# A change to a kernel

A Trainium2 kernel in raw Bass. Each change is traced through the code before it is run; then its result is given, and at the end why.

## The inputs

The reference program's inputs, by name, type and shape:

~~~text
x: float32 [6250, 96]
src: int32 [200000]
dst: int32 [200000]
edge_attr_96: float32 [200000, 96]
L0_gnn_W: float32 [96, 96]
L0_gnn_att_src: float32 [96]
L0_gnn_att_dst: float32 [96]
L0_gnn_bias: float32 [96]
L1_gnn_W_pre: float32 [96, 96]
L1_gnn_b_pre: float32 [96]
L1_gnn_W1: float32 [96, 96]
L1_gnn_b1: float32 [96]
L1_gnn_W2: float32 [96, 96]
L1_gnn_b2: float32 [96]
~~~

## The kernel

This version passes the check below. Parts that the changes do not touch are left out, as marked.

~~~python
from contextlib import ExitStack
import concourse.bass as bass
from concourse import mybir
FP32 = mybir.dt.float32
INT32 = mybir.dt.int32
INT16 = mybir.dt.int16
BF16 = mybir.dt.bfloat16
ALU = mybir.AluOpType
ACT = mybir.ActivationFunctionType
AX = mybir.AxisListType
P = 128
TILES = 8
SLOTS = 5
RING = 3
WIN = 72
SLIM = 40
SLIM_ROUNDS = 19
FAR = 2.0 ** 50
# ... lines 19 to 21 left out
CB = 4
BOOKED = 5
# ... lines 24 to 26 left out
def gnn(nc, x, src, dst, edge_attr, w0, att_src, att_dst, bias0, w_pre, b_pre, w1, b1, w2, b2, out):
    N, D = x.shape
    E = src.shape[0]
    GE = P * TILES
    GROUPS = -(-E // GE)
    ROUNDS = (GROUPS - 1) // SLOTS
    LAST = GROUPS - 1
    LAST_E = E - LAST * GE
    LAST_T = next(t for t in range(1, TILES + 1) if LAST_E % t == 0 and LAST_E // t <= P)
    assert LAST == ROUNDS * SLOTS and LAST_T == TILES // 2
    D1 = D + 1
    D2 = D + 2
# ... lines 39 to 41 left out
    assert LAST_N <= P and CHUNKS % RING == 1
    FULL = N // P
    NP = CHUNKS * CN
    assert NP >= N + WIN
# ... lines 46 to 49 left out
    assert SLIM_G <= TG <= P and 1 < SLIM_ROUNDS < ROUNDS and EVEN < TG - 1
    MB = 3
    MN = MB * P
    MCHUNKS = -(-(FULL + 1 - CB) // MB)
    REST_B = FULL + 1 - MCHUNKS * MB
    assert REST_B == CB == 4
# ... lines 56 to 58 left out
    assert 0 < LAST_P < N - FULL * P
    STORED = 16 * (MCHUNKS + 5)
    DUE = 16
    assert MCHUNKS < DUE
# ... lines 63 to 65 left out
    with ctx:
        def sb(name, shape, dt=FP32):
            return ctx.enter_context(nc.sbuf_tensor(name, shape, dt))
        def sem(name):
            return ctx.enter_context(nc.semaphore(name))
        def sems(name, n):
            return [sem(f"{name}{i}") for i in range(n)]
        table0 = nc.dram_tensor("table0", (N, D2), FP32, kind="Internal").ap()
        table1 = nc.dram_tensor("table1", (N, D), FP32, kind="Internal").ap()
        iota = sb("iota", [P, NP], mybir.dt.int16)
        node = sb("node", [P, 2 * NP])
# ... lines 77 to 86 stand in the diff
        other = sb("other", [P, TILES * WIN])
        score = sb("score", [P, TILES * WIN])
        top = sb("top", [P, WIN])
        top_col = sb("top_col", [WIN, 1])
# ... lines 91 to 96 left out
        onehot_x = sb("onehot_x", [P, TILES * WIN])
        no_node = sb("no_node", [P, TILES], INT32)
        far_dst = sb("far_dst", [P, SLOTS, TILES])
# ... lines 100 to 119 left out
        rows_next = hot[:, :, :, :].rearrange("p s i e -> p (s i e)").bitcast(FP32)[:, 0:SLOTS * TILES * D2]\
# ... lines 121 to 133 left out
        dsts = attr[0:TG, :, :].rearrange("p s n -> p (s n)")[:, 0:2 * GE].bitcast(INT32)\
# ... lines 135 to 154 left out
        ERA = 8
# ... lines 156 to 167 left out
        src_all = node[:, at_src:at_src16].bitcast(INT32)
        src16 = node[:, at_src16:at_got].bitcast(INT16).rearrange("p (r e) -> p r e", r=3)
        got = node[:, at_got:at_got + BOOKED * D].rearrange("p (u d) -> p u d", d=D)
        pair = ctx.enter_context(nc.psum_tensor("pair", [P, 2, 512], FP32))
# ... lines 172 to 178 left out
        s_last = sem("s_last")
# ... lines 180 to 211 left out
        m_g = sem("m_g")
        m_st = sem("m_st")
# ... lines 214 to 225 left out
        class Edge:
            def __init__(self, n):
                self.src = sems(f"e{n}_src", SLOTS)
                self.dst = sems(f"e{n}_dst", SLOTS)
                self.attr = sems(f"e{n}_attr", SLOTS)
                self.rows = sems(f"e{n}_rows", SLOTS)
                self.free = sem(f"e{n}_free")
                self.pad = sem(f"e{n}_pad")
# ... lines 234 to 255 left out
        g_src = sem("g_src")
        g_go = sem("g_go")
# ... lines 258 to 261 left out
        e0, e1 = Edge(0), Edge(1)
# ... lines 263 to 265 left out
        e0_far = sem("e0_far")
# ... lines 267 to 283 left out
        p_dst1 = pair.rearrange("p h n -> p (h n)")[:, TILES * D:TILES * D + TILES]
        assert SLOTS <= 5 and MN + WIN <= 512
        def place0(u, it):
            return rows_next[:, u, :] if second(it) else rows[:, u, :]
        def rows0(u, it):
            return place0(u, it).rearrange("p (j d) -> p j d", j=TILES)
# ... lines 290 to 293 left out
        def wide(t, w, n=TILES):
            return t[:, 0:n * w].rearrange("p (j n) -> p j n", j=n)
        def over_tiles(t, w, n=TILES):
            return t[:, None, :].broadcast_to([P, n, w])
        def over_window(t, w, n=TILES):
            return t[:, 0:n, None].broadcast_to([P, n, w])
# ... lines 300 to 305 left out
        def first(it):
            return isinstance(it, int) and it == 0
        def second(it):
            return isinstance(it, int) and it == 1
        def x_here(eng, c):
            for i, (a, b) in enumerate(parts):
                if a <= c < b:
                    eng.wait_ge(s_x[i], 16)
            if c == CHUNKS - 1:
                eng.wait_ge(s_x[-1], 16)
        def groups(eng, body, after_round=None, alone=0):
            def one(it, w, then):
                for u in range(SLOTS):
                    body(it * SLOTS + u, it, u, (w,) * (SLOTS - u) + (then,) * (u + 1))
                if after_round:
                    after_round(it)
            for it in range(alone):
                one(it, SLIM, SLIM)
            with eng.Fori(alone, SLIM_ROUNDS - 1) as it:
                one(it, SLIM, SLIM)
            one(SLIM_ROUNDS - 1, SLIM, WIN)
            with eng.Fori(SLIM_ROUNDS, ROUNDS - 1) as it:
                one(it, WIN, WIN)
            one(ROUNDS - 1, WIN, WIN)
            return body(LAST, ROUNDS, 0, (WIN,))
        def named(it, u, ws):
            return f"{u}_{ws[0]}_{isinstance(it, int)}_{it is ROUNDS}_{first(it)}_{second(it)}"
        due_regs = {}
        def due_chunks(eng, k):
            return eng.value_load(due_tab[0:1, bass.ds(k, 1)], min_val=0, max_val=(MCHUNKS + 1) * DUE)
        def due(eng, k, body, packed=None):
            if packed is None:
                packed = due_chunks(eng, k)
            with eng.If((packed & (DUE - 1)) > 0):
                if eng not in due_regs:
                    due_regs[eng] = eng.alloc_register("due"), eng.alloc_register("chunk")
                n_reg, chunk_reg = due_regs[eng]
                eng.reg_alu(n_reg, packed, DUE - 1, ALU.bitwise_and)
                eng.reg_alu(chunk_reg, packed, DUE.bit_length() - 1, ALU.logical_shift_right)
                with eng.Fori(0, eng.snap(n_reg, min_val=0, max_val=MCHUNKS)):
                    body(eng.snap(chunk_reg, min_val=0, max_val=MCHUNKS - 1))
                    eng.reg_add(chunk_reg, chunk_reg, 1)
        def rest(eng, body, last, packed=None):
            due(eng, ROUNDS, body, packed)
            last(MCHUNKS)
# ... lines 351 to 353 left out
            return bass.ds(c * MN, blocks * P)
        def every_chunk(*stages):
            for t in range(-max(lead for lead, _ in stages), CHUNKS):
                for lead, body in stages:
# ... lines 358 to 363 stand in the diff
            return u < BOOKED and it is not ROUNDS and not first(it)
        def loaded1(it, u):
            if u >= BOOKED:
                return 16 * (it + 1)
            return 32 * ROUNDS if it is ROUNDS else 32 * it + 16
        def gathered1(it, u):
            if u >= BOOKED:
                return 16 * TILES * (it + 1)
            if it is ROUNDS:
                return 16 * ((TILES - 1) * (ROUNDS - 1) + TILES + LAST_T)
            return 16 * ((TILES - 1) * it + TILES)
        def fetching(it):
            return it is not ROUNDS and it is not ROUNDS - 1
# ... lines 377 to 380 left out
        class Steps:
            def __init__(self, eng, s, base, most):
                self.eng, self.s, self.base, self.n, self.most = eng, s, base, 0, most
            def step(self, ins):
                self.n += 1
                assert self.n <= self.most
                ins.then_inc(self.s, 1)
            def wait(self, n=None):
                self.eng.wait_ge(self.s, self.base + (n or self.n))
            def link(self, ins):
                self.step(ins)
                self.wait()
            def done(self):
                assert self.n == self.most
# ... lines 395 to 421 stand in the diff
            sp.dma_start(w2s[:, :], w2).then_inc(s_w, 16)
            sp.dma_start(b1s[:, :], b1.rearrange("(d a) -> d a", a=1)).then_inc(s_w, 16)
            sp.dma_start(b2s[:, :], b2.rearrange("(d a) -> d a", a=1)).then_inc(s_w, 16)
            sp.dma_start(w0x[D:D1, 0:D], bias0.rearrange("(a d) -> a d", a=1)).then_inc(s_w, 16)
            sp.wait_ge(s_fill, 2)
            sp.dma_start(acc[D:D1, :].rearrange("o (a b) -> o a b", b=P), ones[0:NP // P, :]).then_inc(s_w, 16)
            sp.dma_start(src_last[0:LAST_E // LAST_T, :], src[LAST * GE:E].rearrange("(p j) -> p j", j=LAST_T))\
                .then_inc(s_last, 16)
            def store_table():
                with sp.Fori(0, CHUNKS - 1) as c:
                    sp.wait_ge(a_row, c + 1)
                    sp.dma_start(table0[bass.ds(c * CN, CN), :].rearrange("(b p) d -> p b d", p=P),
# ... lines 434 to 468 stand in the diff
                sp.dma_start(attr[:, u, (TILES - 1) * D:TILES * D], edge_attr[bass.ds(g * GE + cut, P), :])\
# ... lines 470 to 480 stand in the diff
            def store_end(dram, stored):
                for a, b in ((0, LAST_P), (LAST_P, N - FULL * P)):
                    sp.dma_start(dram[FULL * P + a:FULL * P + b, :], by_block(rowt[:, 0, :])[a:b, REST_B - 1, :])\
                        .then_inc(stored, 16)
            def load_table(c):
                a, b = PIECE[c], PIECE[c + 1]
                full = min(b, FULL)
                landed = h_in[min(c, ERA - 2)]
                sp.dma_start(h32[:, a:full, :], table1[a * P:full * P, :].rearrange("(a p) d -> p a d", p=P))\
# ... lines 490 to 518 stand in the diff
            store_end(out, f_st)
        @block.gpsimd
        def _(pool):
            pool.memset(ident[:, :], 0.0).then_inc(s_const, 1)
            pool.wait_ge(s_const, 1)
            pool.affine_select(out=ident[:, :], in_=ident[:, :], compare_op=ALU.not_equal, fill=1.0,
                               base=0, pattern=[[-1, P]], channel_multiplier=1).then_inc(s_const, 1)
            pool.iota(group_no[:, :], pattern=[[SLIM_G, 2]], base=1, channel_multiplier=1)
            pool.iota(chunk_end[:, :], pattern=[[MN, MCHUNKS]], base=MN, channel_multiplier=0)
            pool.iota(steps_i[:, 0, :], pattern=[[SLIM, MAXW]], base=SLIM, channel_multiplier=0)
            pool.iota(steps_i[:, 1, :], pattern=[[WIN, MAXW]], base=WIN, channel_multiplier=0).then_inc(s_const, 1)
# ... lines 530 to 571 stand in the diff
                for a, b in ((0, EVEN), (EVEN, n)):
                    act.dma_start(dsts[a:b, k, :],
                                  dst[(k * SLIM_G + a) * GE:(k * SLIM_G + b) * GE].rearrange("(p e) -> p e", e=GE))\
                        .then_inc(s_dsts, 16)
            tail = E - LAST * GE
            rep = 64
            assert (GE - tail) % rep == 0 and tail >= rep
            act.dma_start(dsts[TG - 1:TG, 1, 0:tail], dst[LAST * GE:E].rearrange("(p e) -> p e", p=1))\
                .then_inc(s_dsts, 16)
            act.dma_start(dsts[TG - 1:TG, 1, tail:GE].rearrange("p (a b) -> p a b", b=rep),
                          dst[E - rep:E].rearrange("(p a b) -> p a b", p=1, a=1)
                          .broadcast_to([1, (GE - tail) // rep, rep])).then_inc(s_dsts, 16)
# ... lines 584 to 587 left out
            for c in range(1, CHUNKS):
                last = act.activation(iota[:, columns(c)], iota[:, 0:CN], ACT.Copy, bias=float(c * CN))
            last.then_inc(s_const, 1)
            def turned(c, u, r):
                act.wait_ge(a_t, c + 1)
                act.activation(acc[0:D, columns(c)], bank[6][0:D, :], ACT.Copy).then_inc(a_tc, 1)
            def columns0(c, u, r):
                act.wait_ge(a_col, c + 1)
                act.activation(adst[:, columns(c)], bank[u][:, :], ACT.Copy)
                act.activation(zcol[:, u, :], bank[3 + u][:, :], ACT.Copy, scale=SLOPE).then_inc(a_colc, 1)
            act.sem_inc(a_tc, 1)
            every_chunk((1, turned), (0, columns0))
            act_lo = [act.alloc_register(f"window{u}") for u in range(SLOTS)]
            def away(g, it, u, w):
# ... lines 602 to 609 stand in the diff
                                          scale=FAR, bias=far_dst[:, u, j:j + 1])
                last.then_inc(t0.away, 1)
            def given(g, it, u, w):
                lo = act.snap(act_lo[u], min_val=0, max_val=N - 1)
                act.wait_ge(t0.shift, g + 1)
                act.activation(p_dst[:, 0:w], adst[:, bass.ds(lo, w)], ACT.Copy)
                if first(it):
                    act.wait_ge(e0_score, g + 1)
                else:
                    act.wait_ge(e0.rows[u], gathered(g, it))
                act.activation(p_src, rows0(u, it)[:, :, D1], ACT.Copy).then_inc(t0.given, 1)
            def weights(g, it, u, ws):
                w = ws[0]
                if g is not LAST and u > 0:
                    away(g + 1, it + (u + 1) // SLOTS, (u + 1) % SLOTS, ws[1])
                act.wait_ge(t0.shift, g + 2)
                act.activation(p_slope(w, tiles_of(g)), by_half(score[:, :], w, tiles_of(g)), ACT.Copy, scale=SLOPE).then_inc(t0.slope, 1)
                act.wait_ge(t0.newp, g + 1)
                act.activation(p_newp[:, 0:w], newp[:, 0:w], ACT.Copy).then_inc(t0.newpb, 1)
                if g is not LAST:
                    if u < SLOTS - 1:
                        given(g + 1, it, u + 1, ws[1])
                    else:
                        given(g + 1, it + 1, 0, ws[1])
# ... lines 634 to 636 left out
                further = act.value_load(win_tab[0:1, 1, bass.ds(g, 1)], min_val=0, max_val=MAXW)
                with act.If(further > 0):
                    before = act.value_load(win_tab[0:1, 2, bass.ds(g, 1)], min_val=0, max_val=GROUPS * MAXW)
                    with act.Fori(0, further) as k:
                        act.wait_ge(tx.score, before + k + 1)
                        act.activation(fade_x[:, 0:w], drop[:, 0:w], ACT.Exp)
                        act.activation(onehot_x[:, 0:TILES * w], score[:, 0:TILES * w], ACT.Exp).then_inc(tx.w, 1)
                if u == SLOTS - 1 and it is not ROUNDS - 1:
                    away(g + 2, it + 1, 1, ws[2])
# ... lines 646 to 649 left out
            def middle(c, blocks=MB):
                table_for(ACT.Tanh, 0)
                act.wait_ge(m_rden, c + 1)
                for b in range(blocks):
                    last = act.activation(rowu[:, 0, b * D:(b + 1) * D], p_node[:, b * D1:b * D1 + D], ACT.Tanh,
                                          scale=rden[:, 0, b:b + 1])
# ... lines 656 to 662 left out
                act.activation(colw[0:D, 0, 0:blocks * P], p_node2[0:D, 0:blocks * P], ACT.Copy).then_inc(m_colw, 1)
                act.wait_ge(m_colw, c + 1)
                act.activation(acc[0:D, nodes(c, blocks)], colw[0:D, 0, 0:blocks * P], ACT.Copy).then_inc(m_acc, 1)
                table_for(ACT.Gelu, 2)
                act.wait_ge(m_h, c + 1)
                act.wait_ge(m_st, 16 * (c + 1))
                act.activation(rowt[:, 0, 0:blocks * D], p_node2[:, 0:blocks * D], ACT.Gelu).then_inc(m_g, 1)
                act.wait_ge(m_g, c + 1)
# ... lines 671 to 677 left out
            def middle_last(c):
                table_for(ACT.Tanh, 0)
                for k, (a, b) in enumerate(HALVES):
                    act.wait_ge(m_rden, c + 1 + k)
                    for i in range(a, b):
                        last = act.activation(rowu[:, 0, i * D:(i + 1) * D],
                                              p_half[k][:, (i - a) * D1:(i - a) * D1 + D], ACT.Tanh,
                                              scale=rden[:, 0, i:i + 1])
# ... lines 686 to 689 left out
                for k, (a, b) in enumerate(HALVES):
                    act.wait_ge(m_x1t, c + 1 + k)
                    act.activation(colw[0:D, 0, cols((a, b))], p_half[k][0:D, 0:HALF * P], ACT.Copy).then_inc(m_colw, 1)
                table_for(ACT.Gelu, 2)
                for k, (a, b) in enumerate(HALVES):
                    act.wait_ge(m_h, c + 1 + k)
                    if k == 0:
                        act.wait_ge(m_st, 16 * (c + 1))
                    act.activation(rowt[:, 0, a * D:b * D], p_half2[k][:, 0:HALF * D], ACT.Gelu).then_inc(m_g, 1)
                act.wait_ge(m_g, c + 2)
                store_third(table1, m_st)
                act.wait_ge(m_colw, c + 2)
                act.activation(acc[0:D, nodes(c, REST_B)], colw[0:D, 0, 0:REST_B * P], ACT.Copy).then_inc(m_acc, 1)
                act.activation(x1[:, bass.ds(c * MB, REST_B), 0:D], by_block(xs[:, 0, :]), ACT.Copy)
            act.sem_inc(t0.w, 1)
            act.sem_inc(m_st, 16)
            act.sem_inc(f_st, 16)
            act.sem_inc(t0.shift, 1)
# ... lines 708 to 714 left out
            groups(act, weights, middle_due, alone=2)
# ... lines 716 to 730 left out
            def final_last(c):
# ... lines 732 to 740 left out
                table_for(ACT.Sqrt, 1)
                act.wait_ge(f_st, 16 * (c + 1))
                act.wait_ge(f_var, c + 2)
                act.activation(var[:, 1, 0:REST_B], var[:, 0, 0:REST_B], ACT.Sqrt).then_inc(f_dev, 1)
# ... lines 745 to 757 stand in the diff
                    .then_inc(g_src16, 1)
            def ahead(g, it, u, ws):
                if first(it):
                    if u == 0:
                        shorten_src(it)
                    for c in MARKED[u]:
                        act.wait_ge(h_in[min(c, ERA - 2)], 16 if c < ERA - 2 else 48)
                        act.activation(tab[:, piece(c), 0, :], h32[:, piece(c), :], ACT.Copy).then_inc(h_hi, 1)
                        act.wait_ge(h_rest, c + 1)
                        act.activation(tab[:, piece(c), 1, :], h32[:, piece(c), :], ACT.Copy).then_inc(h_mid, 1)
                if g is not LAST:
# ... lines 769 to 773 left out
            act.sem_inc(e1_msg, 1)
            act.sem_inc(g_src16, 1)
            act.wait_ge(h_zero, 1)
            feed(0, 0, 0)
            groups(act, ahead, final_due, alone=1)
# ... lines 779 to 781 left out
        def _(pe):
# ... lines 783 to 819 left out
            pe.matmul(p_acc0, zeros[:, 0:D1], zeros[:, 0:WIN], start=True, stop=True).then_inc(e0.acc, 1)
# ... lines 821 to 831 left out
            def attend(g, it, u, ws):
                w = ws[0]
                further = pe.value_load(win_tab[0:1, 1, bass.ds(g, 1)], min_val=0, max_val=MAXW)
                with pe.If(further > 0):
                    before = pe.value_load(win_tab[0:1, 2, bass.ds(g, 1)], min_val=0, max_val=GROUPS * MAXW)
                    with pe.Fori(0, further) as k:
                        spread_top(tx, before + k + 1, w)
                        pe.wait_ge(tx.w, before + k + 1)
                        window_sum(px_acc0, onehot_x[:, :], it, u, range(TILES), w).then_inc(x0_acc, 1)
                        pe.wait_ge(x0_v, (before + k + 1) * 11)
                pe.wait_ge(t0.w, g + 2)
                pe.wait_ge(e0.free, g + SLOTS)
                if g is LAST:
                    window_sum(p_acc0, onehot[:, u, :], it, u, range(LAST_T), w, LAST_T).then_inc(e0.acc, 1)
# ... lines 846 to 850 left out
                window_sum(p_acc0, onehot[:, u, :], it, u, range(TILES // 2, TILES), w).then_inc(e0.acc, 1)
# ... lines 852 to 893 left out
            pe.wait_ge(m_g, MCHUNKS + 2)
            pe.matmul(p_acc1, zeros[:, 0:D], zeros[:, 0:WIN], start=True, stop=True).then_inc(e1.acc, 1)
# ... lines 896 to 923 left out
            def gather_sum(g, it, u, ws):
# ... lines 925 to 927 left out
                elif it is ROUNDS - 1 and u == SLOTS - 1:
                    pe.wait_ge(g_out, (ROUNDS - 1) * 2 + 1)
# ... lines 930 to 932 left out
                pe.wait_ge(e1.free, g + SLOTS)
# ... lines 934 to 947 left out
            pe.wait_ge(e1.free, GROUPS + SLOTS)
# ... lines 949 to 966 left out
        def _(v):
            v.sem_inc(e0.free, SLOTS - 1)
            v.sem_inc(e1.free, SLOTS - 1)
            v.sem_inc(a_peak, RING)
# ... lines 971 to 996 left out
            def rows_made(c, u, r):
                x_here(v, c)
                chunk = x1[:, bass.ds(c * CB, CB), :]
                v.tensor_tensor(by_block(rowu[:, u, :]), chunk[:, :, 0:D],
                                w0src[:, None, :].broadcast_to([P, CB, D]), ALU.mult).then_inc(a_v, 1)
# ... lines 1002 to 1004 left out
            def score_column(u):
                v.wait_ge(e0.rows[u], 16 * TILES)
# ... lines 1007 to 1009 left out
                v.tensor_reduce(rows0(u, 0)[:, :, D1], spare, AX.X, ALU.add).then_inc(e0_score, 1)
            def spans():
# ... lines 1012 to 1020 left out
                v.tensor_tensor(begun[:, :, :], low[:, None, :].broadcast_to([TG, MCHUNKS, 2]),
                                chunk_end[:, :, None].broadcast_to([TG, MCHUNKS, 2]), ALU.is_lt).then_inc(s_v, 1)
# ... lines 1023 to 1042 left out
            def due_made():
# ... lines 1044 to 1047 left out
                v.tensor_tensor(ready[:, :, :], since[:, None, :].broadcast_to([1, ROUNDS, MCHUNKS]),
                                iota[0:1, SLOTS - 1:GROUPS - 1:SLOTS][:, :, None].broadcast_to([1, ROUNDS, MCHUNKS]),
                                ALU.is_le).then_inc(s_v, 1)
                v.memset(ready_n[:, 0:1], 0.0)
                v.memset(ready_n[:, ROUNDS + 1:ROUNDS + 2], float(MCHUNKS))
                v.wait_ge(s_v, 7)
                v.tensor_reduce(ready_n[:, 1:ROUNDS + 1], ready[:, :, :], AX.X, ALU.add).then_inc(s_v, 1)
                v.wait_ge(s_v, 8)
                v.scalar_tensor_tensor(due_tab[:, :], ready_n[:, 0:ROUNDS + 1], DUE - 1.0, ready_n[:, 1:ROUNDS + 2],
# ... lines 1057 to 1070 left out
            def load_window(g):
                return v.value_load(win_tab[0:1, 0, bass.ds(g, 1)], min_val=0, max_val=(MAXW + 1) << BITS)
# ... lines 1073 to 1079 left out
            def window(u, name):
                if u == 0:
                    windows["before"] = v.snap(prev_reg, min_val=0, max_val=N - 1)
                    windows["now"] = v.snap(now_reg, min_val=0, max_val=(MAXW + 1) << BITS)
                now = windows["now"]
                lo_reg, further_reg = v.alloc_register(f"lo_{name}"), v.alloc_register(f"further_{name}")
                v.reg_alu(lo_reg, now, (1 << BITS) - 1, ALU.bitwise_and)
                v.reg_alu(further_reg, now, BITS, ALU.logical_shift_right)
                lo = v.snap(lo_reg, True, min_val=0, max_val=N - 1)
# ... lines 1089 to 1095 stand in the diff
            def largest(t, w, n=TILES):
                v.tensor_reduce(top[:, 0:w], other[:, 0:n * w].rearrange("p (j n) -> p n j", j=n), AX.X, ALU.max)\
                    .then_inc(t.top, 1)
            def shift(st, lo, w):
                st.step(v.tensor_tensor(wide(score, w), wide(other, w), over_tiles(adst[:, bass.ds(lo, w)], w), ALU.add))
            def top_node(st, t, n, w):
                v.wait_ge(t.topt, n)
                st.link(v.tensor_reduce(top_col[0:w, :], p_top[0:w, :], AX.X, ALU.max))
                v.tensor_scalar(top_diag[0:w, 0:w], ident[0:w, 0:w], top_col[0:w, 0:1], None, ALU.mult)\
                    .then_inc(t.diag, 1)
            def candidate(st, t, n, here, w):
                v.wait_ge(t.topb, n)
                st.link(v.tensor_tensor(cand[:, 0:w], p_topb[:, 0:w], adst[:, here], ALU.add))
                st.link(v.scalar_tensor_tensor(cand[:, 0:w], cand[:, 0:w], SLOPE, cand[:, 0:w], ALU.mult, ALU.max))
            STEPS0 = 8
            STEPSX = 11
            def attend(g, it, u, ws):
                w = ws[0]
                lo, further, prev = window(u, "0_" + named(it, u, ws))
                st = Steps(v, e0.v, g * STEPS0, STEPS0)
                v.wait_ge(t0.away, g + 1)
                v.wait_ge(t0.given, g + 1)
                here = bass.ds(lo, w)
                n = tiles_of(g)
                st.link(v.scalar_tensor_tensor(wide(other, w, n), wide(onehot[:, u, :], w, n), -1.0,
                                               over_window(p_src, w, n), ALU.mult, ALU.add))
                largest(t0, w, n)
                after = None if g is LAST else load_window(g + 1)
                v.wait_ge(t0.w, g + 1)
                v.tensor_tensor(wide(score, w, n), wide(other, w, n), over_tiles(p_dst[:, 0:w], w, n), ALU.add)\
                    .then_inc(t0.shift, 1)
                if first(it) and u < SLOTS - 1:
# ... lines 1128 to 1131 left out
                candidate(st, t0, g + 1, here, w)
                v.tensor_tensor(newp[:, 0:w], cand[:, 0:w], peak[:, here], ALU.max).then_inc(t0.newp, 1)
                v.wait_ge(t0.newp, g + 1)
                st.step(v.tensor_tensor(drop[:, 0:w], peak[0:D1, here], newp[0:D1, 0:w], ALU.subtract))
                before_here = bass.ds(prev, w)
                st.link(v.tensor_tensor(acc[:, before_here], acc[:, before_here], fade[:, (u - 1) % SLOTS, 0:w], ALU.mult))
                v.wait_ge(e0.acc, g + 1)
                v.tensor_tensor(acc[:, before_here], acc[:, before_here], p_acc0[:, 0:w], ALU.add).then_inc(e0.free, 1)
                v.wait_ge(t0.newpb, g + 1)
                v.tensor_tensor(wide(score, w, n), wide(score, w, n), over_tiles(p_newp[:, 0:w], w, n), ALU.subtract)\
                    .then_inc(t0.score, 1)
                st.step(v.tensor_tensor(peak[:, here], cand[:, 0:w], peak[:, here], ALU.max))
                st.done()
                with v.If(further > 0):
                    before = v.value_load(win_tab[0:1, 2, bass.ds(g, 1)], min_val=0, max_val=GROUPS * MAXW)
                    v.reg_mov(at_reg, lo)
                    with v.Fori(0, further) as k:
                        v.wait_ge(t0.w, g + 2)
                        v.wait_ge(e0.free, g + SLOTS)
                        v.reg_add(at_reg, at_reg, w)
                        at = v.snap(at_reg, min_val=0, max_val=N - 1)
# ... lines 1153 to 1174 left out
            def normed(st, y, blocks, made, rooted, n, to, given):
# ... lines 1176 to 1178 left out
                v.sem_inc(s_mark, 1)
# ... lines 1180 to 1182 left out
                here = slice(0, blocks)
# ... lines 1184 to 1245 left out
            def middle_due(it):
                v.wait_ge(e0.free, it * SLOTS + 2 * SLOTS - 1)
# ... lines 1248 to 1252 left out
            v.wait_ge(e0.acc, GROUPS + 1)
            v.tensor_tensor(acc[:, bass.ds(prev, WIN)], acc[:, bass.ds(prev, WIN)], fade[:, 0, :], ALU.mult).then_inc(s_v, 1)
            v.wait_ge(s_v, 9)
            v.tensor_tensor(acc[:, bass.ds(prev, WIN)], acc[:, bass.ds(prev, WIN)], p_acc0, ALU.add).then_inc(e0.free, 1)
            v.wait_ge(e0.free, GROUPS + SLOTS)
            rest(v, middle, middle_last, left)
            v.memset(h32[:, FULL, :], 0.0)
            v.memset(src_all[:, BOOKED * P:HC], 0).then_inc(h_zero, 1)
            v.wait_ge(m_acc, MCHUNKS + 1)
            v.sem_inc(g_done, 1)
            v.sem_inc(g_out, 1)
            v.sem_inc(f_var, 1)
# ... lines 1265 to 1285 left out
            def marked(g, it, u, lo, w):
                v.wait_ge(e1_fed, g + 1)
                v.tensor_tensor(wide(onehot[:, u, :], w), over_window(p_dst1, w),
                                over_tiles(iota[:, bass.ds(lo, w)], w), ALU.is_equal).then_inc(e1_hot, 1)
            def multiplied(it, u, tiles):
                v.wait_ge(e1.rows[u], gathered1(it, u))
                return v.tensor_tensor(rows[:, u, 0:tiles * D], rows[:, u, 0:tiles * D], p_attr[:, 0:tiles * D], ALU.mult)
            def multiplied_fetched(it, u):
                v.wait_ge(g_out, it * 2 + (u > 0))
                at = slice((TILES - 1) * D, TILES * D)
                return v.tensor_tensor(rows[:, u, at], got[:, u, :], p_attr[:, at], ALU.mult)
            def added(g, prev, w):
                v.wait_ge(e1.acc, g + 1)
                here = bass.ds(prev, w)
                v.tensor_tensor(acc[0:D, here], acc[0:D, here], p_acc1[:, 0:w], ALU.add).then_inc(e1.free, 1)
            def message(g, it, u, ws):
                w = ws[0]
                lo, further, prev = window(u, "1_" + named(it, u, ws))
                if booked(it, u) and u == 0:
# ... lines 1305 to 1309 left out
                    taken(it, range(1, BOOKED))
                else:
                    marked(g, it, u, lo, w)
                    if booked(it, u):
                        multiplied_fetched(it, u)
                    multiplied(it, u, tiles_of(g) - booked(it, u)).then_inc(e1_msg, 1)
                    added(g, prev, w)
                after = None if g is LAST else load_window(g + 1)
                with v.If(further > 0):
                    before = v.value_load(win_tab[0:1, 2, bass.ds(g, 1)], min_val=0, max_val=GROUPS * MAXW)
                    v.reg_mov(at_reg, lo)
# ... lines 1321 to 1327 stand in the diff
                        v.tensor_tensor(acc[0:D, bass.ds(at, w)], acc[0:D, bass.ds(at, w)], px_acc1[:, 0:w], ALU.add)\
                            .then_inc(x1_v, 1)
                        v.wait_ge(x1_v, before + k + 1)
                if fetching(it):
                    for c in MARKED[u]:
                        if first(it):
                            split_and_mark(it, c)
                        elif c > 0:
                            marks(it, c)
                if g is not LAST:
                    set_window(lo, after, (u + 1) % SLOTS)
                if u == SLOTS - 1 and it is not ROUNDS - 1:
                    next_reg = v.alloc_register("next_" + named(it, u, ws))
                    v.reg_alu(next_reg, after, (1 << BITS) - 1, ALU.bitwise_and)
                    marked(g + 1, it + 1, 0, v.snap(next_reg, min_val=0, max_val=N - 1), ws[1])
                    multiplied(it + 1, 0, TILES - 1)
                return lo
            def final(c, blocks=MB):
# ... lines 1346 to 1351 left out
                st.link(v.tensor_tensor(y, by_block(p_node[:, :])[:, 0:blocks, :], x1[:, bass.ds(c * MB, blocks), 0:D],
# ... lines 1353 to 1356 left out
            def final_due(it):
                v.wait_ge(e1.free, it * SLOTS + 2 * SLOTS - 1)
                due(v, it, final)
            set_window(0, load_window(0), 0)
            prev = groups(v, message, final_due, alone=1)
            left = due_chunks(v, ROUNDS)
            v.wait_ge(e1.acc, GROUPS + 1)
            v.wait_ge(e1.free, GROUPS + SLOTS - 1)
            v.tensor_tensor(acc[0:D, bass.ds(prev, WIN)], acc[0:D, bass.ds(prev, WIN)], p_acc1, ALU.add)\
                .then_inc(e1.free, 1)
            v.wait_ge(e1.free, GROUPS + SLOTS)
# ... lines 1368 to 1401 left out
~~~

## The check

Each version is built for the chip and then run in the instruction-level simulator with its race detector on. The run must end, and the outputs must be finite and agree with the reference within bounds. A version can fail by a data race, a semaphore race, a deadlock, NaN or inf, wrong values, a read of memory that it has not written, or a refusal by the build. The simulator fills memory that was never written with NaN and refuses most reads of bytes that still belong to an earlier tile.

## Change 1, to the kernel above

~~~diff
--- before.py
+++ after.py
@@ -77,10 +77,9 @@
         adst, peak = node[:, 0:NP], node[:, NP:2 * NP]
         acc = sb("acc", [D1, NP])
         x1 = sb("x1", [P, NP // P, D2])
-        src_i = sb("src_i", [P, SLOTS, TILES], INT32)
+        src_i = sb("src_i", [P, 2, SLOTS, TILES], INT32)
         src_last = sb("src_last", [P, LAST_T], INT32)
-        src_next = sb("src_next", [P, SLOTS, TILES], INT32)
-        dst_i = sb("dst_i", [P, SLOTS, TILES], INT32)
+        dst_i = sb("dst_i", [P, 2, SLOTS, TILES], INT32)
         rows = sb("rows", [P, SLOTS, TILES * D2])
         attr = sb("attr", [P, SLOTS, TILES * D])
         onehot = sb("onehot", [P, SLOTS, TILES * WIN])
@@ -358,6 +357,23 @@
                     c = t + lead
                     if 0 <= c < CHUNKS:
                         body(c, c % RING, c // RING)
+        def dst_here(eng, it, u):
+            flat = dst_i[:, :, :, :].rearrange("p b u j -> p (b u j)")
+            if isinstance(it, int):
+                at = (it % 2) * SLOTS * TILES + u * TILES
+                return flat[:, at:at + TILES]
+            at = eng.snap((it & 1) * (SLOTS * TILES) + u * TILES, min_val=0, max_val=(2 * SLOTS - 1) * TILES)
+            return flat[:, bass.ds(at, TILES)]
+        def rounds(eng, body, alone):
+            for it in range(alone):
+                body(it, it % 2)
+            with eng.Fori(alone // 2, (ROUNDS - 1) // 2) as pair:
+                for k in range(2):
+                    body(pair * 2 + k, k)
+            body(ROUNDS - 1, (ROUNDS - 1) % 2)
+        assert (ROUNDS - 1) % 2 == 0 and ROUNDS % 2 == 1
+        def of_round(t, it, ahead=0):
+            return t[bass.ds((it + ahead) * SLOTS * GE, SLOTS * GE)].rearrange("(u e) -> u e", e=GE)
         def gathered(g, it):
             return 16 * (TILES * it + (LAST_T if g is LAST else TILES))
         def booked(it, u):
@@ -395,27 +411,27 @@
         block = ctx.enter_context(nc.Block())
         @block.sync
         def _(sp):
-            def indices(to, of, u, landed):
-                sp.dma_start(to[:, u, :], of[u * GE:(u + 1) * GE].rearrange("(p j) -> p j", j=TILES)).then_inc(landed, 16)
-            indices(src_i, src, 0, e0.src[0])
+            def indices(u):
+                sp.dma_start(src_i[:, 0, u, :], src[u * GE:(u + 1) * GE].rearrange("(p j) -> p j", j=TILES))\
+                    .then_inc(e0.src[u], 16)
+            def round_of(to, of, it, k, landed, ahead=0):
+                sp.dma_start(to[:, k, :, :], of_round(of, it, ahead).rearrange("u (p j) -> p u j", j=TILES))\
+                    .then_inc(landed, 16)
+            indices(0)
             sp.dma_start(w0x[0:D, 0:D], w0).then_inc(s_w0, 16)
             sp.dma_start(att[:, 0:1], att_src.rearrange("(d a) -> d a", a=1)).then_inc(s_w0, 16)
             sp.dma_start(att[:, 1:2], att_dst.rearrange("(d a) -> d a", a=1)).then_inc(s_w0, 16)
             for i, (a, b) in enumerate(parts[:-1]):
                 if i == 3:
                     for u in range(1, SLOTS):
-                        indices(src_i, src, u, e0.src[u])
+                        indices(u)
                 sp.dma_start(x1[:, a * CB:b * CB, 0:D], x[a * CN:b * CN, :].rearrange("(b p) d -> p b d", p=P))\
                     .then_inc(s_x[i], 16)
             sp.wait_ge(s_fill, 1)
             sp.dma_start(x1[0:LAST_N, (CHUNKS - 1) * CB, 0:D], x[(CHUNKS - 1) * CN:N, :]).then_inc(s_x[-1], 16)
-            for u in range(SLOTS):
-                indices(dst_i, dst, u, e0.dst[u])
-            for u in range(SLOTS):
-                sp.wait_ge(e0.src[u], 16)
-                sp.dma_start(src_next[:, u, :],
-                             src[(SLOTS + u) * GE:(SLOTS + u + 1) * GE].rearrange("(p j) -> p j", j=TILES))\
-                    .then_inc(e0.src[u], 16)
+            round_of(dst_i, dst, 0, 0, e0.dst[0])
+            sp.wait_ge(e0.src[0], 16)
+            round_of(src_i, src, 1, 1, e0.src[0])
             sp.dma_start(w_prex[0:D, :], w_pre).then_inc(s_w, 16)
             sp.dma_start(w_prex[D:D1, :], b_pre.rearrange("(a d) -> a d", a=1)).then_inc(s_w, 16)
             sp.dma_start(w1s[:, :], w1).then_inc(s_w, 16)
@@ -434,35 +450,41 @@
                                  x1[:, bass.ds(c * CB, CB), :]).then_inc(a_st, 16)
                 sp.wait_ge(a_row, CHUNKS)
                 sp.dma_start(table0[(CHUNKS - 1) * CN:N, :], x1[0:LAST_N, (CHUNKS - 1) * CB, :]).then_inc(a_st, 16)
-            def load_edges(e, attrs):
-                def body(g, it, u, ws):
-                    n, t = (LAST_E, LAST_T) if g is LAST else (GE, TILES)
-                    m = n // t
-                    sp.wait_ge(e.free, g + 1)
-                    if first(it) and not attrs:
-                        return
-                    if g is LAST:
-                        sp.dma_start(dst_i[:, u, :], no_node[:, :]).then_inc(e.pad, 16)
-                        sp.wait_ge(e.pad, 16)
-                    elif attrs or not second(it):
-                        sp.dma_start(src_i[0:m, u, 0:t], src[bass.ds(g * GE, n)].rearrange("(p j) -> p j", j=t))\
-                            .then_inc(e.src[u], 16)
-                    sp.dma_start(dst_i[0:m, u, 0:t], dst[bass.ds(g * GE, n)].rearrange("(p j) -> p j", j=t))\
-                        .then_inc(e.dst[u], 16)
-                    if attrs:
-                        sp.dma_start(attr[0:m, u, 0:t * D],
-                                     edge_attr[bass.ds(g * GE, n), :].rearrange("(p j) d -> p (j d)", j=t))\
-                            .then_inc(e.attr[u], 16)
-                return body
-            def load_booked(g, u):
+            def load_last(e):
+                sp.dma_start(dst_i[:, 1, 0, :], no_node[:, :]).then_inc(e.pad, 16)
+                sp.wait_ge(e.pad, 16)
+                sp.dma_start(dst_i[0:LAST_E // LAST_T, 1, 0, 0:LAST_T],
+                             dst[LAST * GE:E].rearrange("(p j) -> p j", j=LAST_T)).then_inc(e.dst[0], 16)
+            def load0(it, k):
+                if not first(it):
+                    sp.wait_ge(e0.free, (it + 1) * SLOTS)
+                if it is ROUNDS - 1:
+                    return
+                if first(it):
+                    sp.wait_ge(e0.dst[0], 16)
+                round_of(dst_i, dst, it, 1 - k, e0.dst[0], 1)
+                if not first(it):
+                    round_of(src_i, src, it, 1 - k, e0.src[0], 1)
+            def load_round1(it, k):
+                near = TILES - 1
+                cut = near * P
+                if first(it):
+                    sp.wait_ge(e1.src[0], 16)
+                    sp.wait_ge(e1.dst[0], 16)
+                sp.dma_start(src_i[:, 1 - k, :, 0:near], of_round(src, it, 1)[:, 0:cut].rearrange("u (p j) -> p u j", j=near))\
+                    .then_inc(e1.src[0], 16)
+                sp.dma_start(dst_i[:, 1 - k, :, 0:near], of_round(dst, it, 1)[:, 0:cut].rearrange("u (p j) -> p u j", j=near))\
+                    .then_inc(e1.dst[0], 16)
+                sp.dma_start(dst_i[:, 1 - k, :, near:TILES], of_round(dst, it, 1)[:, cut:GE].rearrange("u (p j) -> p u j", j=1),
+                             allow_slow_non_contiguous=True)\
+                    .then_inc(e1.dst[0], 16)
+            def load_attr(g, it, u):
                 cut = P * (TILES - 1)
                 sp.wait_ge(e1.free, g + 1)
-                sp.dma_start(src_i[:, u, 0:TILES - 1], src[bass.ds(g * GE, cut)].rearrange("(p j) -> p j", j=TILES - 1))\
-                    .then_inc(e1.src[u], 16)
-                sp.dma_start(dst_i[:, u, 0:TILES - 1], dst[bass.ds(g * GE, cut)].rearrange("(p j) -> p j", j=TILES - 1))\
-                    .then_inc(e1.dst[u], 16)
-                sp.dma_start(dst_i[:, u, TILES - 1:TILES], dst[bass.ds(g * GE + cut, P)].rearrange("(p j) -> p j", j=1))\
-                    .then_inc(e1.dst[u], 16)
+                if first(it):
+                    sp.dma_start(attr[:, u, :], edge_attr[bass.ds(g * GE, GE), :].rearrange("(p j) d -> p (j d)", j=TILES))\
+                        .then_inc(e1.attr[u], 16)
+                    return
                 sp.dma_start(attr[:, u, 0:(TILES - 1) * D],
                              edge_attr[bass.ds(g * GE, cut), :].rearrange("(p j) d -> p (j d)", j=TILES - 1))\
                     .then_inc(e1.attr[u], 16)
@@ -470,11 +492,10 @@
                     .then_inc(e1.attr[u], 16)
             def load_booked_src(it):
                 sp.wait_ge(g_src16, it + 1)
-                for k in range(BOOKED):
-                    at = ((it + (it is not ROUNDS - 1)) * SLOTS + k) * GE + P * (TILES - 1)
-                    sp.dma_start(src_all[:, k * P:(k + 1) * P],
-                                 src[bass.ds(at, P)].rearrange("(p e) -> p e", p=1).broadcast_to([P, P]))\
-                        .then_inc(g_src, 16)
+                ahead = 0 if it is ROUNDS - 1 else 1
+                far = of_round(src, it, ahead)[:, P * (TILES - 1):GE].rearrange("(o u) e -> o u e", o=1)
+                sp.dma_start(src_all[:, 0:BOOKED * P].rearrange("p (u e) -> p u e", e=P),
+                             far.broadcast_to([P, SLOTS, P])).then_inc(g_src, 16)
             def store_half(dram, stored):
                 sp.dma_start(dram[MCHUNKS * MN:MCHUNKS * MN + HALF * P, :].rearrange("(b p) d -> p b d", p=P),
                              by_block(rowt[:, 0, :])[:, 0:HALF, :]).then_inc(stored, 16)
@@ -490,29 +511,35 @@
                     .then_inc(landed, 16)
                 if full < b:
                     sp.dma_start(h32[0:N - FULL * P, FULL, :], table1[FULL * P:N, :]).then_inc(landed, 16)
-            plain = load_edges(e1, True)
-            def load1(g, it, u, ws):
-                if booked(it, u):
-                    load_booked(g, u)
-                else:
-                    plain(g, it, u, ws)
-                if u == 0 and it is not ROUNDS and not first(it):
-                    load_booked_src(it)
-                if first(it) and u == SLOTS - 2:
-                    sp.wait_ge(m_g, MCHUNKS + 1)
-                    store_half(table1, m_st)
-                    sp.wait_ge(m_g, MCHUNKS + 2)
-                    store_end(table1, m_st)
-                    load_booked_src(it)
-                if first(it) and u == SLOTS - 1:
+            def load1(it, k):
+                for u in range(SLOTS):
+                    load_attr(it * SLOTS + u, it, u)
+                    if u == 0 and not first(it):
+                        load_booked_src(it)
+                    if first(it) and u == SLOTS - 2:
+                        sp.wait_ge(m_g, MCHUNKS + 1)
+                        store_half(table1, m_st)
+                        sp.wait_ge(m_g, MCHUNKS + 2)
+                        store_end(table1, m_st)
+                        load_booked_src(it)
+                if it is not ROUNDS - 1:
+                    load_round1(it, k)
+                if first(it):
                     sp.wait_ge(h_zero, 1)
                     sp.wait_ge(m_st, STORED)
                     for c in range(ERA):
                         load_table(c)
             store_table()
-            groups(sp, load_edges(e0, False), alone=2)
+            rounds(sp, load0, alone=2)
+            load_last(e0)
             sp.wait_ge(e0.free, GROUPS + SLOTS)
-            groups(sp, load1, alone=1)
+            round_of(src_i, src, 0, 0, e1.src[0])
+            round_of(dst_i, dst, 0, 0, e1.dst[0])
+            rounds(sp, load1, alone=2)
+            sp.wait_ge(e1.free, LAST + 1)
+            load_last(e1)
+            sp.dma_start(attr[0:LAST_E // LAST_T, 0, 0:LAST_T * D],
+                         edge_attr[LAST * GE:E, :].rearrange("(p j) d -> p (j d)", j=LAST_T)).then_inc(e1.attr[0], 16)
             sp.wait_ge(f_o, MCHUNKS + 1)
             store_half(out, f_st)
             sp.wait_ge(f_o, MCHUNKS + 2)
@@ -530,42 +557,47 @@
             pool.iota(key_i[:, :], pattern=[[P, NB]], base=0, channel_multiplier=1)
             pool.iota(iota[:, 0:CN], pattern=[[1, CN]], base=0, channel_multiplier=0).then_inc(s_const, 1)
             pool.wait_ge(s_const, 4)
-            def gather(e, table, width):
-                def body(g, it, u, ws):
-                    if g is LAST:
-                        pool.wait_ge(s_last, 16)
-                        pool.wait_ge(e.free, LAST + 1)
-                        for j in range(LAST_T):
-                            pool.indirect_dma_start(rows[:, u, j * width:(j + 1) * width], None, table,
-                                                    bass.IndirectOffsetOnAxis(ap=src_last[:, j:j + 1], axis=0))\
-                                .then_inc(e.rows[u], 16)
-                        return
-                    pool.wait_ge(e.src[u], 16 * (it + 1))
-                    pool.sem_inc(g_go, 1)
-                    if e is e0 and first(it):
+            def row_gather(to, table, at, landed):
+                pool.indirect_dma_start(to, None, table, bass.IndirectOffsetOnAxis(ap=at, axis=0)).then_inc(landed, 16)
+            def gather_last(e, free, table, width):
+                pool.wait_ge(s_last, 16)
+                pool.wait_ge(free, LAST + 1)
+                for j in range(LAST_T):
+                    row_gather(rows[:, 0, j * width:(j + 1) * width], table, src_last[:, j:j + 1], e.rows[0])
+            def gather0(it, k):
+                for u in range(SLOTS):
+                    if first(it):
+                        pool.wait_ge(e0.src[u], 16)
                         for j in range(TILES):
-                            pool.indirect_dma_start(rows0(u, it)[:, j, 0:D], None, x,
-                                                    bass.IndirectOffsetOnAxis(ap=src_i[:, u, j:j + 1], axis=0))\
-                                .then_inc(e.rows[u], 16)
-                        if u == SLOTS - 1:
+                            row_gather(rows0(u, it)[:, j, 0:D], x, src_i[:, 0, u, j:j + 1], e0.rows[u])
+                        continue
+                    if u == 0:
+                        pool.wait_ge(e0.src[0], 16 * (it + 1))
+                        pool.sem_inc(g_go, 1)
+                    if second(it):
+                        if u == 0:
                             pool.wait_ge(a_st, 16 * CHUNKS)
                             pool.wait_ge(a_peak, CHUNKS + RING)
-                        return
-                    if e is e0 and second(it):
-                        pool.wait_ge(e.rows[u], 16 * TILES)
-                        for j in range(TILES):
-                            pool.indirect_dma_start(rows_next[:, u, j * width:(j + 1) * width], None, table,
-                                                    bass.IndirectOffsetOnAxis(ap=src_next[:, u, j:j + 1], axis=0))\
-                                .then_inc(e.rows[u], 16)
-                        return
-                    for j in range(TILES - (e is e1 and booked(it, u))):
-                        pool.indirect_dma_start(rows[:, u, j * width:(j + 1) * width], None, table,
-                                                bass.IndirectOffsetOnAxis(ap=src_i[:, u, j:j + 1], axis=0))\
-                            .then_inc(e.rows[u], 16)
-                return body
-            groups(pool, gather(e0, table0, D2), alone=2)
+                        pool.wait_ge(e0.rows[u], 16 * TILES)
+                    else:
+                        pool.wait_ge(e0.free, it * SLOTS + u + 1)
+                        pool.sem_inc(g_go, 1)
+                    for j in range(TILES):
+                        row_gather(place0(u, it)[:, j * D2:(j + 1) * D2], table0, src_i[:, k, u, j:j + 1], e0.rows[u])
+            def gather1(it, k):
+                pool.wait_ge(e1.src[0], 16 * (it + 1))
+                pool.sem_inc(g_go, 1)
+                for u in range(SLOTS):
+                    if not first(it):
+                        pool.wait_ge(e1.free, it * SLOTS + u + 1)
+                        pool.sem_inc(g_go, 1)
+                    for j in range(TILES - booked(it, u)):
+                        row_gather(rows[:, u, j * D:(j + 1) * D], table1, src_i[:, k, u, j:j + 1], e1.rows[u])
+            rounds(pool, gather0, alone=2)
+            gather_last(e0, e0.free, table0, D2)
             pool.wait_ge(m_st, STORED)
-            groups(pool, gather(e1, table1, D), alone=1)
+            rounds(pool, gather1, alone=2)
+            gather_last(e1, e1.free, table1, D)
         @block.scalar
         def _(act):
             for k, n in ((0, TG), (1, TG - 1)):
@@ -602,8 +634,9 @@
                 first = act.value_load(win_tab[0:1, 0, bass.ds(g, 1)], min_val=0, max_val=(MAXW + 1) << BITS)
                 act.reg_alu(act_lo[u], first, (1 << BITS) - 1, ALU.bitwise_and)
                 lo = act.snap(act_lo[u], min_val=0, max_val=N - 1)
-                act.wait_ge(e0.dst[u], 16 * (it + 1))
-                act.activation(far_dst[:, u, :], dst_i[:, u, :], ACT.Copy, scale=-FAR).then_inc(e0_far, 1)
+                here = dst_here(act, it, u)
+                act.wait_ge(e0.dst[0], 16 * (it + 1))
+                act.activation(far_dst[:, u, :], here, ACT.Copy, scale=-FAR).then_inc(e0_far, 1)
                 act.wait_ge(e0_far, g + 1)
                 for j in range(tiles_of(g)):
                     last = act.activation(wide(onehot[:, u, :], w)[:, j, :], iota[:, bass.ds(lo, w)], ACT.Square,
@@ -745,13 +778,14 @@
                 act.wait_ge(f_o, c + 2)
                 store_third(out, f_st)
             def feed(g, it, u):
+                here = dst_here(act, it, u)
                 act.wait_ge(e1_msg, g + 1)
-                act.wait_ge(e1.dst[u], loaded1(it, u))
-                act.activation(p_dst1, dst_i[:, u, :], ACT.Copy)
+                act.wait_ge(e1.dst[0], loaded1(it, u))
+                act.activation(p_dst1, here, ACT.Copy)
                 act.wait_ge(e1.attr[u], loaded1(it, u))
                 act.activation(p_attr, attr[:, u, :], ACT.Copy).then_inc(e1_fed, 1)
             def shorten_src(it):
-                act.wait_ge(g_src, 16 * BOOKED * (it + 1))
+                act.wait_ge(g_src, 16 * (it + 1))
                 if not first(it):
                     act.wait_ge(g_hot, it * ERA)
                 act.activation(src16[:, :, 0:ROW3], src_all.rearrange("p (r e) -> p r e", r=3), ACT.Copy)\
@@ -1089,7 +1123,7 @@
                 further = v.snap(further_reg, True, min_val=0, max_val=MAXW)
                 return lo, further, windows["before"]
             def scores(st, lo, it, u, w):
-                st.link(v.tensor_tensor(wide(other, w), over_window(dst_i[:, u, :], w),
+                st.link(v.tensor_tensor(wide(other, w), over_window(dst_here(v, it, u), w),
                                         over_tiles(iota[:, bass.ds(lo, w)], w), ALU.not_equal))
                 st.link(v.scalar_tensor_tensor(wide(other, w), wide(other, w), NEG,
                                                over_window(rows0(u, it)[:, :, D1], w), ALU.mult, ALU.add))
@@ -1321,7 +1355,7 @@
                     with v.Fori(0, further) as k:
                         v.reg_add(at_reg, at_reg, w)
                         at = v.snap(at_reg, min_val=0, max_val=N - 1)
-                        v.tensor_tensor(wide(onehot_x, w), over_window(dst_i[:, u, :], w),
+                        v.tensor_tensor(wide(onehot_x, w), over_window(dst_here(v, it, u), w),
                                         over_tiles(iota[:, bass.ds(at, w)], w), ALU.is_equal).then_inc(x1_hot, 1)
                         v.wait_ge(x1_acc, before + k + 1)
                         v.wait_ge(e1.free, g + SLOTS)
~~~

### Trace

1. Hunks in the diff's order.
   - `src_i` and `dst_i` become `[P, 2, SLOTS, TILES]`, and `src_next` goes.
   - New helpers are `dst_here`, `rounds` and `of_round`.
   - The SP prologue loads dst of round 0 and src of round 1 by the round, on `e0.dst[0]` and `e0.src[0]`.
   - `load_edges` and `load_booked` become `load_last`, `load0`, `load_round1` and `load_attr`.
   - `load_booked_src` becomes one DMA with one `g_src` increment.
   - `load1` and the tail of SP are rewritten.
   - Pool gathers become `gather0`, `gather1` and `gather_last`, with direct waits on `free`.
   - Act `away` and `feed`, and Vector `scores` and the layer-1 further loop, read through `dst_here`; `shorten_src` now waits `16 * (it + 1)`.

2. Does `rounds` visit each round once with the right parity? With alone=2 it runs 0 (k=0) and 1 (k=1). Then `Fori(alone // 2, (ROUNDS - 1) // 2)` gives 2, 3, up to ROUNDS-2. The final call has k=(ROUNDS-1)%2=0. The assert `ROUNDS % 2 == 1` fixes this. `dst_here` at ROUNDS takes bank 1, offset 40, where `load_last` writes `dst_i[:, 1, 0, :]`. Its largest dynamic offset is 40+32=72, and 72+8=80 is the row length. Shapes and parities match.

3. Counts on `e0.dst[0]`. The prologue gives 16. `load0(it)` for it=0..ROUNDS-2 gives 16 each, for round it+1, and `load_last` gives 16. After round r the value is 16(r+1). `away` waits `16 * (it + 1)`, and for LAST 16(ROUNDS+1). The numbers agree.

4. Can the next increment meet an earlier wait? `e0.free` starts at 4 and is g+5 after attend(g). `load0(1)` waits for 10, so attend(5) is done and `away(5)` has passed 32; only then is the DMA raising the count to 48 issued. `load0(0)` first waits for 16 itself. For a middle round, it=10: free 55 means attend(50) is done, so 176 has been seen before 192 is issued. `load_last` follows free >= 5*ROUNDS, with attend(5(ROUNDS-1)) done. Each threshold is reached before its successor is in flight.

5. Is bank 1-k still being read when it is overwritten? It held round it-1. Free >= 5(it+1) proves attend(5it) has added. The last reader of round it-1 is group 5it-1: `away` on Act, proved through `t0.away`, and `scores` in the further loop on Vector, which precedes attend(5it) in that queue. The Trainium skill's ScalarE/VectorE queues are strict FIFO (PSUM page), and the increment sits on the later engine instruction itself. The src bank was read by gathers of round it-1, whose `e0.rows` counts were waited for by those attends. No overlap there.

6. `e0.src[0]`: round 0 gives 16, round 1 gives 16 after `sp.wait_ge(e0.src[0], 16)`, and `load0(it)` for it>=1 gives round it+1. `load0(0)` skips src, since round 1 is already in bank 1. `gather0(it)` waits `16 * (it + 1)` at u=0: 32 at round 1, 48 at round 2. The increment to 48 needs attend(5), whose rows come from a gather issued after Pool saw 32. Slots 1 to 4 use their own semaphores only in round 0. Correct.

7. The old src wait also protected `rows`, since that load followed `free >= g + 1`. That transitive order is gone. Does something replace it? Round 0 writes fresh rows. Round 1 writes `rows_next` through `place0`, after `a_st`, `a_peak` and `e0.rows[u] >= 128`, as before. From round 2, `pool.wait_ge(e0.free, it * SLOTS + u + 1)` is g+1, so attend(g-4) has added the sum of g-5. At g=10 it waits 11, so attend(6) is done and group 5 is summed. `gather_last` waits LAST+1. Rows counts stay 128 per round plus 16*LAST_T. The replacement is complete.

8. Handover to layer 1. SP waits `e0.free >= GROUPS + SLOTS` before writing bank 0 of both buffers, so layer 0 has finished reading. Pool gathers start after `m_st >= STORED`. Group 4's gather of round 0 no longer follows `e1.free >= 5`. Its slot `rows[:, 4]` was last used by group LAST-1 of layer 0, finished by then. What may alias it in left-out lines cannot be told.

9. Layer-1 counts. `e1.dst[0]`: 16 for round 0, two DMAs (32) per `load_round1`, 16 at the end. Round r stands at 16+32r, the end at 32*ROUNDS, exactly `loaded1`. `e1.attr[u]` is 16, then 32 per round, and slot 0 gets a last 16. `e1.src[0]` is 16(it+1). The two dst DMAs may mix, but `loaded1` asks for both whole. Round it+1 starts after `load_attr` of u=4, free >= 5it+5, so message(5it) has added and `feed` saw 32it+16. Closed.

10. Write-after-read in layer 1. Bank 1-k held round it-1, last read by `feed(5it-1)` and Vector's further loop in message(5it-1), both before the add of message(5it). For `rows`, `pool.wait_ge(e1.free, it * SLOTS + u + 1)` for it>=1 does as in step 7. `load_attr` waits g+1 before touching `attr`. LAST waits `e1.free >= LAST + 1`, and bank 1 then holds the finished round ROUNDS-2.

11. Is there a cycle? SP at it=0 needs free 4 for u=3, stores the table tail, loads the booked src, then needs free 5 for u=4. That needs message(0), which needs dst and attr, already issued, and rows 0, gathered after STORED, met by the stores at u=3. `load_round1(0)` then proceeds. In a middle round, Vector's early `multiplied(it + 1, 0, TILES - 1)` at the end of message(5it+4) needs free 5it+6 and src round it+1, released after message(5it). Nothing waits on itself.

12. Layouts. Rounds 1 and up load columns 0..6 with j=7 and column 7 from the far 128 edges, `[P, 5, 1]` on both sides. `gather1` reads j below `TILES - booked(it, u)`, 8 in round 0 and 7 later, so the stale column 7 of `src_i` is never an index. `far` is `[1, 5, 128]` broadcast to `[128, 5, 128]`, the same order as the old five DMAs. `g_src` rises 16 each and `shorten_src` waits `16 * (it + 1)`. The next one waits for `g_src16`, hence after the read.

13. Legality and space. Partitions come from dim 0 on every SBUF side. A 4-byte run stays well under 65,535 descriptors per engine: 640 elements over 16 engines. Space changes from 480 to 640 bytes per partition; the full total is not printed. Support for the keyword `allow_slow_non_contiguous`, register pressure from the extra snaps and any left-out wait on `g_go`, `e0.dst[1..4]` or `g_src` cannot be seen. No printed line waits on `g_go`, whose count changed.

14. Weighing. No printed line yields a fault. The riskiest new access is the gather into `rows` without the old per-group src gate, closed by `pool.wait_ge(e0.free, it * SLOTS + u + 1)` and its layer-1 twin. What remains is a build refusal or a hidden waiter. The forecast is that the version should pass.

Verdict before the run: it passes the check (chance of passing: 80 in 100).

### Result

The version passed the check. It also gave the right result on a Trainium2 chip.

## Why change 1 passed

A near version failed with a semaphore race:

~~~text
SemaphoreRace: Activation (I-1910) waits for semaphore $178 e0_dst0 >= 16, which can be met by SP (I-67) (incremented it to 16) and also by SP (I-107) (incremented it to 32): on hardware the wait may pass after either.
~~~

From that version to this one:

~~~diff
--- before.py
+++ after.py
@@ -461,4 +461,6 @@
                 if it is ROUNDS - 1:
                     return
+                if first(it):
+                    sp.wait_ge(e0.dst[0], 16)
                 round_of(dst_i, dst, it, 1 - k, e0.dst[0], 1)
                 if not first(it):
@@ -467,4 +469,7 @@
                 near = TILES - 1
                 cut = near * P
+                if first(it):
+                    sp.wait_ge(e1.src[0], 16)
+                    sp.wait_ge(e1.dst[0], 16)
                 sp.dma_start(src_i[:, 1 - k, :, 0:near], of_round(src, it, 1)[:, 0:cut].rearrange("u (p j) -> p u j", j=near))\
                     .then_inc(e1.src[0], 16)
~~~

Two loads now share one semaphore, `e0.dst[0]`. The prologue's round 0 load raises it to 16, and `load0(0)` issues the round 1 load, which raises it to 32. Nothing in `load0(0)` waits on `e0.free`, so the only printed line that orders the pair is `sp.wait_ge(e0.dst[0], 16)`. With it, round 0 has landed whole before round 1 is issued, and only the first load can meet `act.wait_ge(e0.dst[0], 16 * (it + 1))` at round 0.

The near version lacks that line. Its message names an Activation wait for `e0_dst0 >= 16` that SP I-67 (to 16) or SP I-107 (to 32) can meet. I-107 is likely the `round_of(dst_i, dst, it, 1 - k, e0.dst[0], 1)` of the first trip.

The deciding rule stands in the message, and the Trainium skill's DMA page agrees: when two DMAs in flight share a semaphore, early engine completions of the second can fill the first one's count. `far_dst` could then be computed from indices that have not landed (not run on a chip).

Later trips need no such wait. `sp.wait_ge(e0.free, (it + 1) * SLOTS)` proves attend(5·it) done, and so `away` past 16(it+1), before the next increment is issued.

The trace in hindsight. Steps 3 and 4 decided it. Step 4 names the very wait the near version lacks ("`load0(0)` first waits for 16 itself") and recounts correctly for later trips: `e0.free` starts at 4, so 10 proves attend(5), and 55 proves attend(50) with 176 seen before 192. 

Step 5's `scores` reader, step 8's aliasing and step 13's unseen waiters rest on left-out lines. The result settles step 13's doubts about the build: the keyword `allow_slow_non_contiguous`, the registers and the space were accepted. The run and the chip result show no harm from the changed `g_go` count or from the removed per-slot loads.

To carry over. When per-slot DMA loads are merged onto one semaphore, check for each pair of successive loads where some wait asks for the first one's count that the second is issued only after the first has landed or its waiter has passed, the first trips above all, where the steady-state wait is skipped.
